# A change to a kernel

A Trainium2 kernel in raw Bass. Each change is traced through the code before it is run; then its result is given, and at the end why.

## The inputs

From the reference program:

~~~python
kernel_name = 'mk_seq_preln_d1_jaxref_r4_b359d8'
~~~

The reference program's inputs, by name, type and shape:

~~~text
L0_attn_x: float32 [16, 512, 256]
L0_attn_W_attn: float32 [256, 768]
L0_attn_b_attn: float32 [768]
L0_attn_W_proj: float32 [256, 256]
L0_attn_b_proj: float32 [256]
L0_ffn_ln_scale: float32 [256]
L0_ffn_ln_bias: float32 [256]
L0_ffn_gate_w: float32 [8, 256]
L0_ffn_Wg: float32 [8, 256, 512]
L0_ffn_Wu: float32 [8, 256, 512]
L0_ffn_Wd: float32 [8, 512, 256]
L0_ffn_sWg: float32 [256, 512]
L0_ffn_sWu: float32 [256, 512]
L0_ffn_sWd: float32 [512, 256]
~~~

## The kernel

This version passes the check below. Parts that the changes do not touch are left out, as marked.

~~~python
from contextlib import ExitStack
import numpy as np
import concourse.bass as bass
from concourse import mybir
F32 = mybir.dt.float32
F32R = mybir.dt.float32r
F16 = mybir.dt.float16
BF16 = mybir.dt.bfloat16
I32 = mybir.dt.int32
ALU = mybir.AluOpType
ACT = mybir.ActivationFunctionType
# ... lines 12 to 18 stand in the diff
MASKED = -1e30
ROWS_AHEAD = 4
# ... lines 21 to 24 left out
    def link(self, engine, instruction):
        instruction.then_inc(self.sem, 1)
        self.n += 1
        engine.wait_ge(self.sem, self.base + self.n)
def some(value):
    return not isinstance(value, int) or value > 0
def build(nc, x, w_attn, b_attn, w_proj, b_proj, ln_scale, ln_bias, gate_w, Wg, Wu, Wd, sWg, sWu, sWd, rope, out):
    NTOK, C = x.shape
    T = 512
    NB = NTOK // T
    NT = T // P
# ... lines 36 to 38 left out
    NG = H // GH
    UN = 5
# ... lines 41 to 43 left out
    E = Wg.shape[0]
    HID = Wg.shape[2]
    TILES = NTOK // P
# ... lines 47 to 64 left out
    with ExitStack() as ctx:
        def sb(name, shape, dt):
            return ctx.enter_context(nc.sbuf_tensor(name, shape, dt))
        ctx_a = ctx.enter_context(ExitStack())
        def sb_a(name, shape, dt):
            return ctx_a.enter_context(nc.sbuf_tensor(name, shape, dt))
        def sem(name):
            return ctx.enter_context(nc.semaphore(name))
        pair_s = ctx.enter_context(nc.psum_tensor("pair_s", [P, 2, 512], F32))
        pair_t = ctx.enter_context(nc.psum_tensor("pair_t", [P, 2, 512], F32))
        bank = [pair_s[:, 0], pair_s[:, 1], pair_t[:, 0], pair_t[:, 1]]
        bank += [ctx.enter_context(nc.psum_tensor(f"bank{i}", [P, 512], F32)) for i in range(4, 8)]
        ps_s, ps_t, ps_o, ps_q, ps_m, ps_y = bank[0:2], bank[2:4], bank[4], bank[5], bank[6], bank[7]
        ident_h = sb("ident_h", [P, P], F16)
        wsh = sb("wsh", [P, SLOT], F16)
        var_all = sb("var_all", [P, TILES], F32)
        early = sb("early", [P, SLOT // 2 + 3 * 256], F32)
        ident = sb("ident", [P, P], F32)
# ... lines 83 to 85 left out
        neghalf = sb("neghalf", [P, 4], F32)
        top = sb("top", [P, 3, 4], F32)
# ... lines 88 to 93 stand in the diff
        lg_s = sb("lg_s", [P, 1], F32)
        gate_t = sb("gate_t", [P, CC, E], F32)
# ... lines 96 to 98 left out
        ones_f = sb("ones_f", [P, P], F32)
        sgb = sb("sgb", [P, 2, E], F32)
# ... lines 101 to 108 left out
        bcol = sb_a("bcol", [P, 4], F32)
        qk_max = sb_a("qk_max", [P, 2], F32)
        qk_top = sb_a("qk_top", [P, 2], F32)
# ... lines 112 to 118 left out
        mv = sb_a("mv", [P, NT, 2], F32)
        rstd = sb_a("rstd", [P, NT], F32)
# ... lines 121 to 177 left out
        zeros = sb("zeros", [P, TILES], F32)
        nblk = sb("nblk", [P, 10, E], F32)
        one_from = sb("one_from", [P, 1], F32)
        slot_f = sb("slot_f", [P, 2, TILES], F32)
        slot_i = sb("slot_i", [P, 2, TILES], I32)
        row_i = sb("row_i", [P, 3, 2, TILES], I32)
        dest_i = sb("dest_i", [P, TILES, 2], I32)
        tok_w = sb("tok_w", [P, TILES, 2, 2], I32)
# ... lines 186 to 199 left out
        ps_x, ps_l = bank[3], bank[5]
        ps_x16 = ps_x[:].bitcast(F16)
        ps_lx = [bank[k][:].bitcast(F16) for k in (0, 1, 4, 6)]
        ps_r = bank[5]
        ps_gate, ps_up, ps_down = (bank[0], bank[2]), (bank[1], bank[7]), (bank[4], bank[6])
        names = ("k_filled const_in w_in x_in0 x_in1 res_in ops0 ops1 qks0 qks1 "
                 "pool_const attn_w qk_topped biascols scales_done "
                 "xn_done shift_done xnT_in xh_done xl_done qk_in qkf_done qkh_done qkl_done v_in v_done "
                 "s_in max_done m_in m_done mrow_in t_in exp_done sel_done pv_in o_done "
                 "ot_in y_done yT_in yT_done pr_in x1_done xb_done "
                 "var_done rstd_done varb_done rstdb_done xf_done hi_done lo_done "
# ... lines 211 to 217 stand in the diff
                 "weights_done pool_passed sp_passed dve_passed").split()
        S = {n: sem(n) for n in names}
# ... lines 220 to 225 left out
        LOADS_AT, FIRST_AT, SCALE_AT, SECOND_AT = 2, 10, 19, 20
# ... lines 227 to 240 left out
        X_BIAS = ((1, 4), (2, 0), (2, 3), (2, 4))
        X1, X1_STATS, X1_VARIANCE = ((3, 4), (1, 1)), ((0, 0), (1, 2)), ((0, 4), (2, 4))
# ... lines 243 to 249 stand in the diff
        def half_lag(j, *tables):
            lag, before = head_lag(PROJ_B, j), PROJ_B[j]
# ... lines 252 to 264 left out
        def batches(engine, body):
            full = dict(cur=True, prev=True, prev2=True, nxt=True, nxt2=True)
# ... lines 267 to 269 left out
            for b in range(3, NB - 3):
                body(b, b % 2, **full)
            body(NB - 3, 1, **full)
            body(NB - 2, 0, **{**full, "nxt2": False})
            body(NB - 1, 1, **{**full, "nxt2": False, "nxt": False})
            body(NB, 0, cur=False, prev=True, prev2=True, nxt=False, nxt2=False)
            body(NB + 1, 1, cur=False, prev=False, prev2=True, nxt=False, nxt2=False)
# ... lines 277 to 285 left out
        DRAIN = [(NB, g, s) for g in range(NG) for s in range(UN)][9:] + [
# ... lines 287 to 315 left out
        def scale_columns(dve, link, r):
# ... lines 317 to 323 left out
            nc.vector.tensor_copy(wsc[:, r, 3:4], wsc[:, r, 0:1]).then_inc(S["wlo_done" if r == 0 else "top_in"], 1)
# ... lines 325 to 327 left out
        def _(sp):
            def load_x(b, par):
                sp.dma_start(x_in[:, par], xv[b]).then_inc(x_loaded[par], 16)
            def store_qk(n, par, j):
                sp.wait_ge(S["qkl_done"], 4 * n + 2 * j + 2)
                sp.sem_inc(S["sp_passed"], 1)
                if some(LOADS * (n - 1)):
                    sp.wait_ge(ops_in[j], LOADS * (n - 1))
                    sp.sem_inc(S["sp_passed"], 1)
# ... lines 337 to 339 left out
            def load_qk(n, par, j, third, a):
                if third == a == 0:
                    sp.wait_ge(qk_stored[j], 32 * n + 32)
                    sp.sem_inc(S["sp_passed"], 1)
                    if some(UN * (4 * (n - 2) + 2 * j + 2)):
                        sp.wait_ge(S["t_in"], UN * (4 * (n - 2) + 2 * j + 2))
                        sp.sem_inc(S["sp_passed"], 1)
# ... lines 347 to 350 left out
            def load_shift(G, par, g):
                sp.wait_ge(S["m_done"], G + 1)
                sp.sem_inc(S["sp_passed"], 1)
# ... lines 354 to 358 left out
            sp.wait_ge(S["pool_const"], 1)
# ... lines 360 to 370 left out
                    for a in range(2):
                        load_qk(0, 0, j, third, a)
# ... lines 373 to 379 stand in the diff
            def store_half(b, j):
                sp.wait_ge(S["lo_done"], 2 * b + j + 1)
                sp.sem_inc(S["sp_passed"], 1)
# ... lines 383 to 385 left out
            def body(b, par, cur, prev, prev2, nxt, nxt2):
                if nxt2:
                    sp.wait_ge(S["xn_done"], b + 1)
                    sp.sem_inc(S["sp_passed"], 1)
                    load_x(b + 2, par)
                for g in range(NG):
                    G = 4 * b + g
                    has1 = (cur or g < 1) and (prev or g >= 1)
                    for s in range(UN):
                        if s == M_SP and has1:
                            load_shift(G - 1, par if g >= 1 else 1 - par, (g - 1) % 4)
                        for j in range(2):
                            late = QK_LOW[2 * j + 1] < QK[2 * j + 1]
                            n, there = (b, cur and prev) if late else (b + 1, nxt)
# ... lines 400 to 402 left out
                            piece = UN * g + s - (UN * QK_LOAD[j][0] + QK_LOAD[j][1])
                            if there and 0 <= piece < 6:
                                load_qk(n, npar, j, piece // 2, piece % 2)
                        if prev and (g, s) == XRES:
                            if some(2 * (b - 1)):
                                sp.wait_ge(S["x1_done"], 2 * (b - 1))
                                sp.sem_inc(S["sp_passed"], 1)
# ... lines 410 to 419 left out
            def logit_rows(q):
                if q < 2:
                    sp.wait_ge(S["xn_done"], NB)
                    sp.wait_ge(S["stats_taken"], NB)
# ... lines 424 to 430 left out
            sp.wait_ge(S["lo_done"], 2 * NB)
            for stored in (*x1_stored, *xhl_stored):
                sp.wait_ge(stored, 16 * NB)
            sp.wait_ge(S["lg_in"], PAIRS)
# ... lines 435 to 466 left out
            for u in range(SH_UNITS):
                if u == LOADS_AT:
                    sp.wait_ge(S["lg_in"], TILES // 2)
                for n in (2 * u, 2 * u + 1):
                    if n + 6 < TILES:
                        rows(n + 6)
                    store(n)
                    if n + ROWS_AHEAD < TILES:
# ... lines 475 to 477 left out
                if u == SH_UNITS - 2:
                    for k in range(3):
                        sp.wait_ge(scattered[k], 32 * len(range(k, TILES, 3)))
# ... lines 481 to 483 left out
        def _(pool):
            link = Count(S["pool_link"])
            nc.gpsimd.memset(wa[:, 2, :], 0.0).then_inc(S["pool_const"], 1)
            link.link(pool, nc.gpsimd.memset(ident[:], 0.0))
            link.link(pool, nc.gpsimd.affine_select(
                out=ident[:], in_=ident[:], compare_op=ALU.not_equal, fill=1.0, base=0,
                pattern=[[-1, P]], channel_multiplier=1))
            nc.gpsimd.tensor_copy(ident_h[:], ident[:])
# ... lines 492 to 497 stand in the diff
                rows = slice(64 * half, 64 * half + 64)
# ... lines 499 to 511 left out
                link.link(pool, nc.gpsimd.affine_select(
                    out=pick[rows, 1, 64:127], in_=pick[rows, 1, 64:127], compare_op=ALU.not_equal, fill=1.0, base=0,
# ... lines 514 to 526 stand in the diff
                if some(32 * n):
                    pool.wait_ge(qk_stored[i // 2], 32 * n)
# ... lines 529 to 533 left out
            def residual_rstd(bp, j):
                pool.wait_ge(S["varb_done"], 2 * bp + j + 1)
                pool.sem_inc(S["pool_passed"], 1)
                nc.gpsimd.tensor_tensor(rstdb[:], mvb[:, :, 1], neghalf[:, 0:2],
                                        ALU.pow).then_inc(S["rstdb_done"], 1)
            def select(G, u, half):
                pool.wait_ge(S["exp_done"], UN * G + u + 1)
                pool.sem_inc(S["pool_passed"], 1)
# ... lines 542 to 552 left out
            def body(b, par, cur, prev, prev2, nxt, nxt2):
                for g in range(NG):
                    G = 4 * b + g
                    has1 = (cur or g < 1) and (prev or g >= 1)
                    has2 = (cur or g < 2) and (prev or g >= 2)
                    for s in range(UN):
                        if s >= LAG - UN and has1:
                            select(G - 1, s + UN - LAG, (g - 1) % 2)
                        elif s < LAG - UN and has2:
                            select(G - 2, s + 2 * UN - LAG, g % 2)
                        for i in range(4):
                            for at, half in ((QK_HIGH[i], qk_high), (QK_LOW[i], qk_low)):
                                if (g, s) == at and at < QK[i] and cur and prev:
# ... lines 566 to 568 left out
                        if prev:
                            for t in range(NT):
                                if (g, s) == X_BIAS[t]:
                                    if t == 0:
                                        pool.wait_ge(S["const_in"], 48)
                                        pool.wait_ge(S["res_in"], 16 * b)
                                        pool.sem_inc(S["pool_passed"], 1)
# ... lines 576 to 578 left out
                        if nxt2:
                            if (g, s) == RSTD:
# ... lines 581 to 590 stand in the diff
                pool.wait_ge(stored, 16 * NB)
            pool.wait_ge(S["lg_in"], PAIRS)
# ... lines 593 to 599 left out
            nc.gpsimd.iota(iota_j[:], [[P, TILES]], base=0, channel_multiplier=0,
                           allow_small_or_imprecise_dtypes=True)
            for k in range(2):
                nc.gpsimd.iota(tok_w[:, :, k, 0], [[P, TILES]], base=0, channel_multiplier=1)
# ... lines 604 to 616 left out
            nc.gpsimd.tensor_tensor(rvar[:, 1], rvar[:, 0], rhalf[:], ALU.pow).then_inc(S["route_rstd"], 1)
# ... lines 618 to 620 left out
            def scatter(t):
                pool.wait_ge(S["u_in"], SCATTERS_AT + 2 * t // 3)
                pool.sem_inc(S["pool_passed"], 1)
                if t > 2:
                    pool.wait_ge(scattered[t % 3], 32 * (t // 3))
                    pool.sem_inc(S["pool_passed"], 1)
                for k in range(2):
# ... lines 628 to 638 stand in the diff
            pool.wait_ge(S["blk_done"], 1)
            def gather(k):
                pool.wait_ge(S["xT_in"], N_SH + k - GATHERED + 1)
                pool.sem_inc(S["pool_passed"], 1)
# ... lines 643 to 646 left out
            def add(k):
                if k > 1:
                    pool.wait_ge(y_added[(k - 2) % ROWS_AHEAD], 16 * ((k - 2) // ROWS_AHEAD) + 16)
                    pool.sem_inc(S["pool_passed"], 1)
                if k > 0:
# ... lines 652 to 655 left out
                    pool.sem_inc(S["pool_passed"], 1)
                pool.wait_ge(S["y_out"], N_SH + k + 1)
                pool.sem_inc(S["pool_passed"], 1)
# ... lines 659 to 664 left out
            for stored in y_stored:
                pool.wait_ge(stored, 16 * (TILES // ROWS_AHEAD))
# ... lines 667 to 675 left out
        def _(act):
            def normalise(n, par, t):
# ... lines 678 to 681 left out
                last = nc.scalar.activation(xn[:, t], x_in[:, par, t], ACT.Identity, bias=shift[:, t:t + 1],
                                            scale=rstd[:, t:t + 1])
# ... lines 684 to 690 left out
            def qk_rows(n, i, src=ps_q):
# ... lines 692 to 694 left out
                nc.scalar.activation(qkf[:, i % 2, :], src[:], ACT.Identity,
                                     bias=bcol[:, i:i + 1]).then_inc(S["qkf_done"], 1)
            def first_high(i):
                act.wait_ge(S["qk_in"], i + 1)
# ... lines 699 to 714 stand in the diff
            def exponentials(G, u, half):
                if u == 0 and some(G - 1):
                    act.wait_ge(S["pv_in"], G - 1)
                act.wait_ge(S["t_in"], UN * G + u + 1)
# ... lines 719 to 721 left out
            def shift_rows(G, half):
# ... lines 723 to 725 left out
                nc.scalar.activation(m_row[:, half], ps_m[0:NT * GH, 0:P], ACT.Copy, scale=1.0 / SHIFT_UNIT
# ... lines 727 to 733 left out
            def body(b, par, cur, prev, prev2, nxt, nxt2):
                for g in range(NG):
                    G = 4 * b + g
                    has1 = (cur or g < 1) and (prev or g >= 1)
                    has2 = (cur or g < 2) and (prev or g >= 2)
                    for s in range(UN):
                        for i in range(4):
                            if cur and prev and (g, s) == QK_ROWS[i] and QK_ROWS[i] < QK[i]:
# ... lines 742 to 744 left out
                        if s >= LAG - UN and has1:
                            exponentials(G - 1, s + UN - LAG, (g - 1) % 2)
                        elif s < LAG - UN and has2:
# ... lines 748 to 775 left out
                        if not cur and prev and (g, s) in PREP_HIGH:
                            m = PREP_HIGH.index((g, s))
                            off, n = MATS[m]
                            act.wait_ge(S["top_in"], 1)
# ... lines 780 to 784 left out
            def take_pair(k, to, src):
                act.wait_ge(S["lxT_in"], k + 1)
                if k > 1:
                    act.wait_ge(S["lg_in"], k - 1)
                else:
                    act.wait_ge(S["xnT_in"], 2 * NB)
                nc.scalar.copy(to[:, 1].rearrange("p t c n -> p (t c n)"), src).then_inc(S["lxt_done1"], 1)
            batches(act, body)
            act.wait_ge(S["lo_done"], 2 * NB)
            act.wait_ge(S["lg_in"], PAIRS)
            def second(e, k):
                off, n = MATS[k]
                act.wait_ge(S["wlo_done"], 3 * e + 1)
                nc.scalar.activation(wbuf[:, e * SLOT + off:e * SLOT + off + n],
                                     wraw[:, e + 1, off // 2:off // 2 + n],
                                     ACT.Copy, scale=wsc[:, 0, k:k + 1]).then_inc(S["whi_done"], 1)
# ... lines 801 to 834 left out
            for stored in y_stored:
                act.wait_ge(stored, 16 * (TILES // ROWS_AHEAD))
# ... lines 837 to 854 left out
        def _(dve):
            link = Count(S["dve_link"])
            def stats(n, par, j):
                if j == 0:
                    dve.wait_ge(x_loaded[par], 8 * n + 16 - 8 * par)
                    if some(n):
                        dve.wait_ge(S["xn_done"], n)
                for t in (2 * j, 2 * j + 1):
                    last = nc.vector.bn_stats(st6[:, t], x_in[:, par, t])
                if j == 1:
                    last.then_inc(S["stats_taken"], 1)
            def variance(n):
                dve.wait_ge(S["stats_taken"], n + 1)
                dve.sem_inc(S["dve_passed"], 1)
                for t in range(NT):
                    last = nc.vector.bn_aggr(mv[:, t], st6[:, t])
                link.link(dve, last)
                nc.vector.tensor_scalar(mv[:, :, 1], mv[:, :, 1], EPS, None,
                                        ALU.add).then_inc(S["var_done"], 1)
            def input_shift(n):
                dve.wait_ge(S["rstd_done"], n + 1)
                nc.vector.scalar_tensor_tensor(out=shift[:], in0=mv[:, :, 0], scalar=-1.0, in1=rstd[:],
                                               op0=ALU.mult, op1=ALU.mult).then_inc(S["shift_done"], 1)
# ... lines 878 to 881 left out
            def first_low(i):
                dve.wait_ge(S["qkf_done"], i + 1)
                nc.vector.scalar_tensor_tensor(out=qkl[:, i, :], in0=QK_BANK[i][:], scalar=bcol[:, i:i + 1],
# ... lines 885 to 896 left out
            def prologue():
# ... lines 898 to 901 left out
                link.link(dve, nc.vector.memset(v_op[:, :, :, :, HD:HD + 1].rearrange(
                    "p a t h d -> p (a t h) d"), 1.0))
# ... lines 904 to 910 stand in the diff
                cosv = cs[:, 0:1, :].broadcast_to([P, 3, 256])
# ... lines 912 to 917 stand in the diff
                link.link(dve, nc.vector.tensor_tensor(od, od, rope_t[:, 0], ALU.add))
                for s in range(2):
                    last = nc.vector.tensor_reduce(qk_max[:, s:s + 1], wa[:, :, 256 * s:256 * s + 256],
                                                   mybir.AxisListType.XY, ALU.max, apply_absolute_value=True)
                last.then_inc(S["attn_w"], 1)
                dve.wait_ge(S["qk_topped"], 1)
                link.link(dve, nc.vector.tensor_scalar(qk_top[:], qk_top[:], 1e-30, None, ALU.max))
                link.link(dve, nc.vector.tensor_scalar(qk_top[:].bitcast(I32), qk_top[:].bitcast(I32),
                                                       0x7F800000, None, ALU.bitwise_and))
                link.link(dve, nc.vector.reciprocal(qk_inv[:], qk_top[:]))
                link.link(dve, nc.vector.tensor_scalar(qk_scale[:], qk_inv[:], 16.0, None, ALU.mult))
                nc.vector.scalar_tensor_tensor(out=exp_scale[:], in0=qk_top[:, 0:1], scalar=1.0 / 256,
                                               in1=qk_top[:, 1:2], op0=ALU.mult, op1=ALU.mult)
                for s in range(2):
# ... lines 932 to 956 stand in the diff
                dve.wait_ge(S["s_in"], UN * G + u + 1)
                if u == 0:
# ... lines 959 to 961 left out
                if u < 2:
                    last = nc.vector.tensor_reduce(dst[:, :, u, 3], pair_s[:], AX_X, ALU.max)
                elif u < 4:
                    c = u - 2
                    nc.vector.tensor_reduce(dst[:, :, c, 2], pair_s[:, :, 0:384], AX_X, ALU.max)
                    last = nc.vector.tensor_reduce(dst[:, :, c, 0], pair_s[:, :, 384:512], AX_X, ALU.max)
                else:
                    last = nc.vector.tensor_reduce(dst[:, :, :, 1],
                                                   pair_s[:].rearrange("p a (c n) -> p a c n", c=2), AX_X, ALU.max)
                last.then_inc(S["max_done"], 1)
# ... lines 972 to 981 left out
            def residual(bp, j):
# ... lines 983 to 987 left out
                nc.vector.tensor_tensor(x1[:, j].rearrange("p t c -> p (t c)"), ps_m[:],
# ... lines 989 to 995 left out
            def residual_variance(bp, j):
                dve.wait_ge(S["x1_taken"], 2 * bp + j + 1)
                dve.sem_inc(S["dve_passed"], 1)
# ... lines 999 to 1019 left out
            def prepare_maxima():
                dve.wait_ge(S["shw_in"], 48)
                dve.wait_ge(S["misc_in"], 48)
                link.link(dve, nc.vector.memset(top[:], 0.0))
                nc.vector.memset(run3[:], 0.0)
                nc.vector.tensor_reduce(top[:, 1, 0:3], shared_raw.rearrange("p (m n) -> p m n", m=3), AX_X,
# ... lines 1026 to 1028 left out
                        last = nc.vector.tensor_scalar(gs_t[:, CC * k + c], gate_t[:, c], lns[:, k, c:c + 1], None,
                                                       ALU.mult)
# ... lines 1031 to 1038 stand in the diff
                link.link(dve, nc.vector.tensor_scalar(gate_hl[:, 0], gs_t[:, 0:CC], wsc[:, 2, 0:1], None,
                                                       ALU.mult))
# ... lines 1041 to 1046 stand in the diff
            def prepare_low(m):
                off, n = MATS[m]
                dve.wait_ge(S["shsplit_done"], m + 1)
                nc.vector.scalar_tensor_tensor(out=wsh[:, off + n:off + 2 * n],
                                               in0=shared_raw[:, off // 2:off // 2 + n],
                                               scalar=wsc[:, 1, m:m + 1], in1=wsh[:, off:off + n],
                                               op0=ALU.mult, op1=ALU.subtract).then_inc(S["gprep"], 1)
            def body(b, par, cur, prev, prev2, nxt, nxt2):
                for g in range(NG):
                    G = 4 * b + g
                    for s in range(UN):
                        if cur:
# ... lines 1059 to 1066 left out
                        if nxt2:
                            for j in range(2):
                                if (g, s) == STATS[j]:
                                    stats(b + 2, par, j)
                            if (g, s) == VARIANCE:
                                variance(b + 2)
                            if (g, s) == SHIFT:
                                input_shift(b + 2)
# ... lines 1075 to 1083 left out
                            rows(bp, j)
                        for j, bp in halves_here((g, s), LOW, b, prev, prev2):
# ... lines 1086 to 1093 stand in the diff
                        if k < PAIRS and k % 2 == 0:
                            take_pair(k, xtl, ps_lx[0])
            def take_pair(k, to, src):
                dve.wait_ge(S["lxT_in"], k + 1)
                if k > 1:
                    dve.wait_ge(S["lg_in"], k - 1)
                else:
                    dve.wait_ge(S["xnT_in"], 2 * NB)
# ... lines 1102 to 1104 left out
            ranks = ps_r[:].rearrange("p (t e) -> p t e", e=E)
            inclt = incl[:].rearrange("p e t -> p t e")
            def per_tile(v):
                return v.unsqueeze(2).broadcast_to([P, TILES, E])
            def per_expert(v):
                return v.unsqueeze(1).broadcast_to([P, TILES, E])
            def step(instruction):
                link.link(dve, instruction)
            def route_logits():
                dve.wait_ge(S["route_rstd"], 1)
                dve.wait_ge(S["lg_in"], TILES // 2)
# ... lines 1116 to 1118 left out
                step(V.tensor_tensor(lg[:], lg[:], per_expert(sgb[:, 1]), ALU.add))
            def largest(k, src):
                step(V.tensor_reduce(m12[:, k], src[:], AX_X, ALU.max))
# ... lines 1122 to 1124 left out
            def one_hot(k):
                step(V.tensor_reduce(rw[:, 0], tmp[:], AX_X, ALU.min))
# ... lines 1127 to 1184 left out
            def place():
# ... lines 1186 to 1219 left out
            dve.wait_ge(S["lo_done"], 2 * NB)
            for stored in (*x1_stored, *xhl_stored):
                dve.wait_ge(stored, 16 * NB)
            dve.wait_ge(S["lg_in"], PAIRS)
# ... lines 1224 to 1228 left out
            def first(e, k):
# ... lines 1230 to 1236 left out
                nc.vector.sem_inc(S["wmax_done"], 1)
            def second(e, k):
                off, n = MATS[k]
                dve.wait_ge(S["whi_done"], 3 * e + k + 1)
                nc.vector.scalar_tensor_tensor(
# ... lines 1242 to 1244 left out
                    op0=ALU.mult, op1=ALU.subtract).then_inc(S["wlo_done"], 1)
# ... lines 1246 to 1270 left out
            for u in range(SH_UNITS):
# ... lines 1272 to 1279 left out
                    result(2 * u - 1)
                for stage in AFTER.get(u, ()):
# ... lines 1282 to 1289 stand in the diff
            result(TILES - 2)
            result(TILES - 1)
# ... lines 1292 to 1300 left out
            def routed(u, first, slot, turn, sizes):
# ... lines 1302 to 1311 left out
        def _(pe):
# ... lines 1313 to 1353 left out
                    last.then_inc(S["v_in"], 1)
            def prologue():
# ... lines 1356 to 1368 stand in the diff
                    for t in range(2):
                        project_v(0, j, t, V_BANK[j])
                for i in range(2, 4):
# ... lines 1372 to 1377 stand in the diff
                    pe.wait_ge(S["max_done"], UN * G + u)
                def mm(pair, q, lo, start):
# ... lines 1380 to 1402 left out
            def maxima(b, G, g):
                pe.wait_ge(S["max_done"], UN * G)
# ... lines 1405 to 1412 left out
            def shifted(G, par, gg, u):
                if u == 0:
                    pe.wait_ge(S["mrow_in"], MROWS * (G + 1))
                if some(UN * G + u):
                    pe.wait_ge(S["exp_done"], UN * G + u)
# ... lines 1418 to 1433 left out
            def mix(G, gg, vpar, nb, piece):
# ... lines 1435 to 1439 left out
                pe.wait_ge(S["sel_done"], UN * G + (2, 4, 4, 5)[piece])
# ... lines 1441 to 1469 left out
            def project_out(b, g, bp, j, t, tail):
                if t == 0:
                    pe.wait_ge(S["yT_done"], 2 * bp + j + 1)
                    pe.wait_ge(S["m_done"], 4 * NB if tail else 4 * b + g)
# ... lines 1474 to 1480 left out
            def body(b, par, cur, prev, prev2, nxt, nxt2):
                for g in range(NG):
                    G = 4 * b + g
                    has1 = (cur or g < 1) and (prev or g >= 1)
                    has2 = (cur or g < 2) and (prev or g >= 2)
                    for s in range(UN):
                        if cur:
                            scores(b, par, G, g, s)
                        if s >= LAG - UN and has1:
                            shifted(G - 1, par if g >= 1 else 1 - par, (g - 1) % 4, s + UN - LAG)
                        elif s < LAG - UN and has2:
                            shifted(G - 2, par if g >= 2 else 1 - par, (g - 2) % 4, s + 2 * UN - LAG)
# ... lines 1493 to 1512 left out
                        for j, bp in heads_here((g, s), PROJ, b, prev, prev2):
# ... lines 1514 to 1519 stand in the diff
                                for c in range(CC):
                                    last = nc.tensor.matmul(bank[0][:, E * k:E * (k + 1)], ones_f[:],
                                                            gs_t[:, CC * k + c], start=(c == 0), stop=(c == CC - 1))
                            last.then_inc(S["gsum"], 1)
                        k = drain_slot(b, g, s)
                        if k < PAIRS:
                            transpose_pair(k, lrow[:, k // 2 % 2], lrow_loaded[k // 2 % 2], 16 * (k // 4) + 16,
                                           ps_lx[k % 2])
                        if 0 < k <= PAIRS:
                            logits(k - 1, xtl)
            def transpose_pair(k, source, loaded, arrived, to):
                pe.wait_ge(loaded, arrived)
                if k < 2:
                    pe.wait_ge(S["gprep"], 2)
                    pe.wait_ge(S["max_done"], UN * 4 * NB)
# ... lines 1535 to 1542 left out
            def logits(k, rows):
                pe.wait_ge(S[f"lxt_done{k % 2}"], k // 2 + 1)
                if k == 0:
                    pe.wait_ge(S["top_in"], 2)
                    pe.wait_ge(S["qkl_done"], 4 * NB)
                    pe.wait_ge(S["v_done"], 2 * NB)
# ... lines 1549 to 1552 left out
                last.then_inc(S["lg_in"], 1)
            batches(pe, body)
            pe.wait_ge(S["lo_done"], 2 * NB)
            for stored in (*x1_stored, *xhl_stored):
                pe.wait_ge(stored, 16 * NB)
# ... lines 1558 to 1603 left out
            def routed(u, first, slot, turn, sizes):
# ... lines 1605 to 1610 left out
                if after:
                    pe.reg_load(offset[1 - par], unit_off[0:1, bass.ds(u + 1, 1)])
                    unit_rows(u + (SH_UNITS + 1), row_gathered, [place_of(slot, turn, n + t) for t in range(after)])
                if before:
                    unit_down(u + (SH_UNITS - 1), 1 - par, before, first + (N_SH - before), at(offset_down))
            def place_of(slot, turn, step):
                here, count = slot_of(slot, turn, step)
# ... lines 1618 to 1621 left out
            pe.wait_ge(S["gprep"], 4)
            for u in range(SH_UNITS):
# ... lines 1624 to 1634 left out
                    unit_down(u - 1, 1 - u % 2, 2, 2 * u - 2, None)
                if u == TOTALS_AT:
# ... lines 1637 to 1642 stand in the diff
                                     ).then_inc(S["ranks_in"], 1)
            unit_down(SH_UNITS - 1, (SH_UNITS - 1) % 2, 2, TILES - 2, None)
            pe.wait_ge(S["wlo_done"], 3 * E + 1)
# ... lines 1646 to 1677 left out
~~~

## The check

Each version is built for the chip and then run in the instruction-level simulator with its race detector on. The run must end, and the outputs must be finite and agree with the reference within bounds. A version can fail by a data race, a semaphore race, a deadlock, NaN or inf, wrong values, a read of memory that it has not written, or a refusal by the build. The simulator fills memory that was never written with NaN and refuses most reads of bytes that still belong to an earlier tile.

## Change 1, to the kernel above

~~~diff
--- before.py
+++ after.py
@@ -12,7 +12,6 @@
 AX_X = mybir.AxisListType.X
 RMAX = bass.bass_isa.ReduceOp.max
 P = 128
-BEFORE_MAX = 28
 EPS = 1e-5
 X_SCALE = 2048.0
 SHIFT_UNIT = 32768.0
@@ -88,6 +87,7 @@
         inv = sb("inv", [P, 3, 4], F32)
         wsc = sb("wsc", [P, 3, 4], F32)
         run3 = sb("run3", [P, 3], F32)
+        peak = sb("peak", [8, 1 + 8], F32)
         silu_s = sb("silu_s", [P, 2], F32)
         h_s = sb("h_s", [P, 2], F32)
         y_s = sb("y_s", [P, 2], F32)
@@ -211,7 +211,7 @@
                  "x1_out0 x1_out1 xhl_out0 xhl_out1 dve_link pool_link "
                  "shw_in shsplit_done misc_in bconst row_in0 row_in1 row_in2 row_in3 row_in4 row_in5 row_in6 row_in7 rowg0 rowg1 rowg2 rowg3 rowg4 rowg5 rowg6 rowg7 x1t_in0 x1t_in1 x1t_in2 x1t_in3 w_exp "
                  "xT_in xt_done g_in sg_done u_in h_done hh_done hl_done yp_in y_out "
-                 "y_st0 y_st1 y_st2 y_st3 lg_in top_in topped wmax_done whi_done wlo_done gprep gsum "
+                 "y_st0 y_st1 y_st2 y_st3 lg_in top_in topped wmax_done whi_done wlo_done gprep gsum peak_in peak_out "
                  "stats_taken x1_taken route_var route_rstd exp_in exp_out sel_ready totals_in totals_taken ranks_in slots_done "
                  "zero_st scattered0 scattered1 scattered2 rows_in blk_done added0 added1 added2 added3 spare_st "
                  "lrow_in0 lrow_in1 lrow_in2 lxT_in lxt_done0 lxt_done1 row_w_done "
@@ -243,7 +243,7 @@
         RSTD_B, ROWS = ((0, 4), (3, 0)), ((1, 3), (3, 1))
         HIGH, LOW = ((1, 4), (3, 1)), ((2, 0), (3, 3))
         XRES, ROWS_OUT = (1, 2), ((2, 2), (3, 4))
-        PREP_MAX, PREP_TOP, PREP_SCALE, PREP_SUM = (0, 4), (1, 0), (1, 1), (1, 1)
+        PREP_MAX, PREP_TOP, PREP_SPREAD, PREP_SCALE, PREP_SUM, PREP_TAKE = (0, 4), (1, 0), (1, 1), (1, 1), (1, 3), (1, 4)
         PREP_HIGH, PREP_LOW = ((1, 2), (1, 3), (1, 4)), ((1, 3), (1, 4), (2, 0))
         def head_lag(table, j):
             return 0 if table[j] >= O_T[0] else 1
@@ -373,7 +373,7 @@
             sp.dma_start(gate_t[:], gate_w).then_inc(S["misc_in"], 16)
             sp.dma_start(lns[:, 0], ln_scale).then_inc(S["misc_in"], 16)
             sp.dma_start(lns[:, 1], ln_bias).then_inc(S["misc_in"], 16)
-            sp.wait_ge(S["scales_done"], 1)
+            sp.wait_ge(S["scales_done"], 2)
             for k, (src, n) in enumerate(((sWg, HID), (sWu, HID), (sWd, C))):
                 sp.dma_start(shared_raw[:, k * CC * HID:(k + 1) * CC * HID].rearrange("p (c n) -> p c n", n=n),
                              src.rearrange("(c p) n -> p c n", p=P)).then_inc(S["shw_in"], 16)
@@ -492,6 +492,14 @@
             nc.gpsimd.memset(one[:], 1.0)
             nc.gpsimd.memset(ones_f[:], 1.0)
             nc.gpsimd.memset(neghalf[:], -0.5).then_inc(S["pool_const"], 1)
+            def input_rstd(n):
+                pool.wait_ge(S["var_done"], n + 1)
+                pool.sem_inc(S["pool_passed"], 1)
+                nc.gpsimd.tensor_tensor(rstd[:], mv[:, :, 1], neghalf[:], ALU.pow).then_inc(S["rstd_done"], 1)
+            pool.wait_ge(S["pool_const"], 2)
+            input_rstd(0)
+            pool.wait_ge(S["attn_w"], 1)
+            nc.gpsimd.partition_all_reduce(qk_top[:], qk_max[:], P, RMAX).then_inc(S["qk_topped"], 1)
             link.link(pool, nc.gpsimd.memset(mask[:], 0.0))
             link.link(pool, nc.gpsimd.memset(pick[:], 0.0))
             for half in range(2):
@@ -514,13 +522,6 @@
                     pattern=[[-1, 63]], channel_multiplier=1))
             nc.gpsimd.sem_inc(S["pool_const"], 1)
             pool.wait_ge(S["pool_const"], 3)
-            def input_rstd(n):
-                pool.wait_ge(S["var_done"], n + 1)
-                pool.sem_inc(S["pool_passed"], 1)
-                nc.gpsimd.tensor_tensor(rstd[:], mv[:, :, 1], neghalf[:], ALU.pow).then_inc(S["rstd_done"], 1)
-            input_rstd(0)
-            pool.wait_ge(S["attn_w"], 1)
-            nc.gpsimd.partition_all_reduce(qk_top[:], qk_max[:], P, RMAX).then_inc(S["qk_topped"], 1)
             input_rstd(1)
             def qk_high(n, i):
                 pool.wait_ge(S["qkf_done"], 4 * n + i + 1)
@@ -581,10 +582,6 @@
                                 input_rstd(b + 2)
                         for j, bp in halves_here((g, s), RSTD_B, b, prev, prev2):
                             residual_rstd(bp, j)
-                        if not cur and prev and (g, s) == PREP_TOP:
-                            pool.wait_ge(S["gprep"], 1)
-                            nc.gpsimd.partition_all_reduce(top[:, 1:3, :], top[:, 1:3, :], P, RMAX
-                                                           ).then_inc(S["topped"], 1)
             batches(pool, body)
             pool.wait_ge(S["lo_done"], 2 * NB)
             for stored in (*x1_stored, *xhl_stored):
@@ -628,11 +625,7 @@
                     pool.indirect_dma_start(
                         out=tok_d, out_offset=bass.IndirectOffsetOnAxis(ap=dest_i[:, t, k:k + 1], axis=0),
                         in_=tok_w[:, t, k, :], in_offset=None).then_inc(scattered[t % 3], 16)
-            for t in range(BEFORE_MAX):
-                scatter(t)
-            pool.wait_ge(S["wmax_done"], 3 * E)
-            nc.gpsimd.partition_all_reduce(top[:, 0, 0:3], run3[:], P, RMAX).then_inc(S["topped"], 1)
-            for t in range(BEFORE_MAX, TILES):
+            for t in range(TILES):
                 scatter(t)
             pool.wait_ge(S["rows_in"], 16)
             pool.wait_ge(S["spare_st"], 32)
@@ -699,16 +692,17 @@
                 nc.scalar.activation(qkh[:, i, :], QK_BANK[i][:], ACT.Identity,
                                      bias=bcol[:, i:i + 1]).then_inc(S["qkf_done"], 1)
             def prologue():
-                act.wait_ge(S["pool_const"], 3)
                 for t in range(NT):
                     normalise(0, 0, t)
                 for c in range(2):
                     xn_high(0, c, XN_BANK[c])
-                act.wait_ge(S["scales_done"], 1)
-                for i in range(4):
+                act.wait_ge(S["scales_done"], 2)
+                for i in range(2):
                     first_high(i)
                 for t in range(NT):
                     normalise(1, 1, t)
+                for i in range(2, 4):
+                    first_high(i)
             prologue()
             exp_by = act.alloc_register("exp_by")
             act.reg_load(exp_by, exp_scale[0:1, 0:1].bitcast(I32))
@@ -904,7 +898,6 @@
                 stats(0, 0, 0)
                 stats(0, 0, 1)
                 variance(0)
-                input_shift(0)
                 dve.wait_ge(S["w_in"], 48)
                 ev = wa[:, :, 0:512].rearrange("p k (i e) -> p k i e", e=2)[:, :, :, 0]
                 od = wa[:, :, 0:512].rearrange("p k (i e) -> p k i e", e=2)[:, :, :, 1]
@@ -912,6 +905,7 @@
                 sinv = cs[:, 1:2, :].broadcast_to([P, 3, 256])
                 nc.vector.tensor_tensor(rope_t[:, 0], ev, sinv, ALU.mult)
                 link.link(dve, nc.vector.tensor_tensor(rope_t[:, 1], od, sinv, ALU.mult))
+                input_shift(0)
                 nc.vector.tensor_tensor(ev, ev, cosv, ALU.mult)
                 link.link(dve, nc.vector.tensor_tensor(od, od, cosv, ALU.mult))
                 nc.vector.tensor_tensor(ev, ev, rope_t[:, 1], ALU.subtract)
@@ -932,25 +926,26 @@
                     w_s = wa[:, :, 256 * s:256 * s + 256]
                     last = nc.vector.tensor_scalar(w_s, w_s, qk_scale[:, s:s + 1], None, ALU.mult)
                 last.then_inc(S["attn_w"], 1)
-                dve.wait_ge(S["biascols"], 1)
-                nc.vector.tensor_copy(bcol[:], ps_m[:, 0:4])
+                dve.wait_ge(S["attn_w"], 2)
                 link.link(dve, nc.vector.tensor_copy(wah[:], wa[:, 0:2, :]))
                 nc.vector.tensor_tensor(wal[:], wa[:, 0:2, :], wah[:].bitcast(F32),
                                         ALU.subtract).then_inc(S["scales_done"], 1)
+                dve.wait_ge(S["biascols"], 1)
+                nc.vector.tensor_copy(bcol[:], ps_m[:, 0:4]).then_inc(S["scales_done"], 1)
             def prologue_qkv():
                 dve.wait_ge(S["const_in"], 48)
                 for c in range(2):
                     xn_low(0, c, XN_BANK[c])
+                stats(1, 1, 0)
+                stats(1, 1, 1)
+                variance(1)
                 for i in range(2):
                     first_low(i)
+                input_shift(1)
                 for j in range(2):
                     values(0, 0, j, V_BANK[j])
                 for i in range(2, 4):
                     first_low(i)
-                stats(1, 1, 0)
-                stats(1, 1, 1)
-                variance(1)
-                input_shift(1)
             prologue()
             prologue_qkv()
             def row_max(G, g, u):
@@ -1031,8 +1026,14 @@
                 link.link(dve, last)
                 nc.vector.tensor_reduce(top[:, 2, 0:1], gs_t[:, 0:CC], mybir.AxisListType.XY, ALU.max,
                                         apply_absolute_value=True).then_inc(S["gprep"], 1)
+            def peaks(n, turn, place):
+                dve.wait_ge(S["peak_in"], turn)
+                link.link(dve, nc.vector.tensor_reduce(peak[0:n, 0:1], place[0:n, 0:P], AX_X, ALU.max))
+                nc.vector.tensor_scalar(peak[0:n, 1:1 + n], ident[0:n, 0:n], peak[0:n, 0:1], None, ALU.mult
+                                        ).then_inc(S["peak_out"], 1)
             def prepare_scales():
                 dve.wait_ge(S["topped"], 1)
+                link.link(dve, nc.vector.tensor_copy(top[:, 1:3].rearrange("p r k -> p (r k)"), bank[1][:, P:P + 8]))
                 scale_columns(dve, link, 1)
                 power_scale(dve, link, 2)
                 nc.vector.tensor_scalar(lg_s[:], top[:, 2, 0:1], 2.0 ** -25, None, ALU.mult)
@@ -1041,6 +1042,7 @@
                 nc.vector.scalar_tensor_tensor(out=gate_hl[:, 1], in0=gs_t[:, 0:CC], scalar=wsc[:, 2, 0:1],
                                                in1=gate_hl[:, 0], op0=ALU.mult, op1=ALU.subtract
                                                ).then_inc(S["top_in"], 1)
+            def prepare_sums():
                 dve.wait_ge(S["gsum"], 1)
                 link.link(dve, nc.vector.tensor_copy(sgb[:], bank[0][:, 0:2 * E].rearrange("p (k e) -> p k e",
                                                                                            k=2)))
@@ -1086,8 +1088,12 @@
                             low(bp, j)
                         if not cur and prev and (g, s) == PREP_MAX:
                             prepare_maxima()
+                        if not cur and prev and (g, s) == PREP_TOP:
+                            peaks(8, 1, bank[1])
                         if not cur and prev and (g, s) == PREP_SCALE:
                             prepare_scales()
+                        if not cur and prev and (g, s) == PREP_TAKE:
+                            prepare_sums()
                         if not cur and prev and (g, s) in PREP_LOW:
                             prepare_low(PREP_LOW.index((g, s)))
                         k = drain_slot(b, g, s)
@@ -1282,8 +1288,11 @@
                     stage()
                 for e, k in expert_parts(u, FIRST_AT, 3):
                     first(e, k)
+                if u == SCALE_AT - 1:
+                    peaks(3, 2, ps_r)
                 if u == SCALE_AT:
                     dve.wait_ge(S["topped"], 2)
+                    link.link(dve, nc.vector.tensor_copy(top[:, 0, 0:3], ps_r[:, P:P + 3]))
                     scale_columns(dve, link, 0)
                 for e, k in expert_parts(u, SECOND_AT, 2):
                     second(e, k)
@@ -1356,13 +1365,13 @@
                 for c in range(2):
                     transpose_xn(0, c, XN_BANK[c])
                 pe.wait_ge(S["attn_w"], 2)
-                pe.wait_ge(S["pool_const"], 3)
+                pe.wait_ge(S["pool_const"], 2)
                 for i in range(4):
                     col = 256 * (i % 2) + P * (i // 2)
                     last = nc.tensor.matmul(ps_m[:, i:i + 1], wa[0:1, 2, col:col + P], one[0:1, :],
                                             start=True, stop=True)
                 last.then_inc(S["biascols"], 1)
-                pe.wait_ge(S["scales_done"], 1)
+                pe.wait_ge(S["scales_done"], 2)
                 for i in range(2):
                     project_qk(0, i, QK_BANK[i])
                 for j in range(2):
@@ -1372,6 +1381,8 @@
                     project_qk(0, i, QK_BANK[i])
             prologue()
             def scores(b, par, G, g, u):
+                if G == u == 0:
+                    pe.wait_ge(S["pool_const"], 3)
                 if u == 0 and g % 2 == 0:
                     pe.wait_ge(ops_in[g // 2], LOADS * (b + 1))
                 if some(UN * G + u):
@@ -1514,6 +1525,15 @@
                             project_out(b, g, bp, j, 0, not cur)
                         for j, bp in heads_here((g, s), PROJ_B, b, prev, prev2):
                             project_out(b, g, bp, j, 1, not cur)
+                        if not cur and prev and (g, s) == PREP_TOP:
+                            pe.wait_ge(S["gprep"], 1)
+                            pe.wait_ge(S["max_done"], UN * 4 * NB)
+                            nc.tensor.transpose(bank[1][0:8, 0:P], top[:, 1:3].rearrange("p r k -> p (r k)"), ident[:]
+                                                ).then_inc(S["peak_in"], 1)
+                        if not cur and prev and (g, s) == PREP_SPREAD:
+                            pe.wait_ge(S["peak_out"], 1)
+                            nc.tensor.matmul(bank[1][:, P:P + 8], ones_f[0:8, :], peak[0:8, 1:9], start=True, stop=True
+                                             ).then_inc(S["topped"], 1)
                         if not cur and prev and (g, s) == PREP_SUM:
                             pe.wait_ge(S["top_in"], 2)
                             for k in range(2):
@@ -1637,6 +1657,13 @@
                     pe.wait_ge(S["sel_ready"], 1)
                     nc.tensor.matmul(ps_r[:], ones_b[:], sel[:].rearrange("p t e -> p (t e)"), start=True, stop=True
                                      ).then_inc(S["totals_in"], 1)
+                if u == SCALE_AT - 1:
+                    pe.wait_ge(S["wmax_done"], 3 * E)
+                    nc.tensor.transpose(ps_r[0:3, 0:P], run3[:], ident[:]).then_inc(S["peak_in"], 1)
+                if u == SCALE_AT:
+                    pe.wait_ge(S["peak_out"], 2)
+                    nc.tensor.matmul(ps_r[:, P:P + 3], ones_f[0:3, :], peak[0:3, 1:4], start=True, stop=True
+                                     ).then_inc(S["topped"], 1)
                 if u == RANKS_AT:
                     pe.wait_ge(S["totals_taken"], 1)
                     nc.tensor.matmul(ps_r[:], before_b[:], sel[:].rearrange("p t e -> p (t e)"), start=True, stop=True
~~~

### Trace

**Step 1. Hunks in order.**
- `BEFORE_MAX` removed; `peak` [8, 9] F32 added (36 bytes per partition); semaphores `peak_in`, `peak_out` added.
- Slot table: `PREP_SPREAD` (1,1) new, `PREP_SUM` moves from (1,1) to (1,3), `PREP_TAKE` (1,4) new.
- SP, ACT and PE wait for `scales_done` 2 instead of 1.
- Pool: `input_rstd(0)` and the `qk_top` reduce move ahead of `mask` and `pick`; both later `partition_all_reduce` calls go; the scatters become one loop.
- ACT prologue: the `pool_const` 3 wait goes; `normalise(1, 1, t)` moves between `first_high(1)` and `first_high(2)`.
- DVE prologue: `input_shift(0)` later; `bcol` copy after `wal`, with a second `scales_done`; `stats(1)`, `variance(1)`, `input_shift(1)` earlier.
- DVE tail: `peaks`, a copy from `bank[1]`, and `prepare_sums` split out of `prepare_scales`, run at `PREP_TAKE`; `peaks(3, 2, ps_r)` and a copy from `ps_r`.
- PE: `pool_const` waits 2 (prologue) and 3 (first `scores`); transpose and spread matmul on `bank[1]`, later on `ps_r` (`bank[5]`).

**Step 2. Constants on Pool.** Are `ident`, `one` and `ones_f` complete where they are read at `pool_const` 2? Increment 1 is the `wa` memset, increment 2 the `neghalf` memset, issued after `one` and `ones_f`. The Trainium skill gives GpSimd as strict FIFO per Q7 core, each core owning fixed partitions, and an instruction completes only when all eight cores are done. So 2 implies the earlier ones. `pool.wait_ge(S["pool_const"], 2)` closes `neghalf` for `input_rstd(0)`.

**Step 3. ACT without its wait.** PE's `transpose_xn` needs the identity, and ACT no longer waits for 3. `normalise` reads `shift` and `rstd`; `input_shift` waits `rstd_done` 1, which Pool raises after its own wait for 2. If `normalise` waits `shift_done` in the left-out lines, the identity is ordered before the transposes through that chain. `mask` and `pick` are covered by `if G == u == 0: pe.wait_ge(S["pool_const"], 3)`, the first item of the first body trip.

**Step 4. Prologue cycle?** Pool waits `var_done` 1, then `attn_w` 1. DVE reaches `variance(0)`, the rope products, `input_shift(0)` (needs `rstd_done` 1, given by then), then `attn_w` 1. `qk_topped` follows, then `attn_w` 2, `wal`, then `biascols` from PE, which needs `attn_w` 2 and `pool_const` 2. DVE then makes `scales_done` 2. No loop. `wah` reads `wa` after `dve.wait_ge(S["attn_w"], 2)`.

**Step 5. Batch 1 moved up.** `stats(1,1,0)` waits `xn_done` 1, so `normalise(0)` has finished with `rstd` and `shift`. `variance(1)` overwrites `mv` after `input_shift(0)`, whose wait for `rstd_done` 1 also ends Pool's read of `mv`. `first_low(0)` and `first_low(1)` need `qkf_done` 1 and 2, which ACT gives before `normalise(1)`; `input_shift(1)` needs `rstd_done` 2, which Pool gives after `pool_const` 3. ACT then resumes with `first_high(2)`. `first_low` reads `bcol` after a `qkf_done` that follows `scales_done` 2. It runs through.

**Step 6. `peaks` arithmetic.** `top[:, 1:3]` is 8 columns, all written by `memset(top[:], 0.0)` first. The transpose gives [8, 128] in `bank[1]` columns 0..127. The reduce fills `peak[0:8, 0:1]`, linked; the next instruction builds a diagonal in `peak[0:8, 1:9]`. `ones_f[0:8, :]` transposed times it gives [128, 8], each column one maximum, in columns 128..135. All operands start at partition 0, so no quadrant mix. DVE copies after `topped` 1. `peak_in` 1 and `peak_out` 1 alternate. The values and order hold.

**Step 7. `bank[1]` against its neighbours.** Earlier use is `pair_s[:, 1]` by row maxima; PE waits `max_done` of `UN * 4 * NB` before the transpose. Next use is `ps_lx[1]`, written by `transpose_pair(1)`, which waits `gprep` 2. `gprep` 1 is `prepare_maxima`; `gprep` 2 is `prepare_low(0)` at DVE (1,3), after `prepare_scales` at (1,1) has copied `bank[1]`. Closed by that wait.

**Step 8. `bank[0]` under the new slots.** Writers: the gsum matmuls into `bank[0][:, E * k:E * (k + 1)]`, and `transpose_pair` with `ps_lx[k % 2]`, where `ps_lx[0]` is `bank[0]`. Reader: `tensor_copy(sgb[:], bank[0][:, 0:2 * E]...)`. Is the read ordered before the first transpose?

`DRAIN` begins with the list of (NB, g, s) from entry 9 on. With UN = 5, entry 9 is g = 1, s = 4. So the printed list gives k = 0 at (1,4), in the trip b = NB where `not cur and prev` holds.

Before: `prepare_scales` at DVE (1,1) ended with the `gsum` wait and the `sgb` copy, linked. `prepare_low(0)` at (1,3) came afterwards on the same engine, so `gprep` 2 certified the copy.

After, on DVE: (1,1) `prepare_scales`, `top_in` 2; (1,3) `prepare_low(0)`, `gprep` 2; (1,4) `prepare_sums`, waiting `gsum`, reading `bank[0]`; then `prepare_low(1)`, `gprep` 3.

After, on PE: (1,3) waits `top_in` 2, gsum matmuls into `bank[0]`, `gsum` 1; (1,4) `transpose_pair(0)` waits `lrow_loaded[0]` at 16, `gprep` 2 and `max_done`, then writes `bank[0]`.

`gprep` reaches 2 before `prepare_sums`, and does not depend on `gsum` at all: `prepare_low(0)` waits only `shsplit_done` 1, from ACT's `PREP_HIGH` at (1,2).

**Step 9. Does another wait order them?** `max_done` was full before this trip. `lrow_loaded[0]` is SP's row load, whose printed conditions are `xn_done` and `stats_taken`. After `prepare_sums` DVE's printed releases are `gprep` 3 and its `take_pair(0)`, which itself waits `lxT_in` 1. A PE wait for either is absent: the printed `if k < 2:` names 2. The `sgb` copy increments only DVE's own link semaphore. Lines 1535 to 1542 and other PE work at (1,4) are left out; they are unchanged by the diff, and the old code needed nothing beyond `gprep` 2 for this copy.

So the PE write to `bank[0]` and the DVE read of it are unordered. The Trainium skill states that a TensorE write and a VectorE read in one bank and quadrant together are a collision, even on disjoint columns. If the transpose lands first, `sgb` also takes wrong data.

**Step 10. Remaining places.** `ps_r` at `SCALE_AT - 1` = 18 and 19: PE waits `wmax_done` 3·E and `peak_out` 2, DVE waits `peak_in` 2 and `topped` 2. `run3` is finished by `wmax_done`. Whether the totals and ranks reads of `bank[5]` lie clear depends on left-out stage constants. The removed Pool reduces leave no orphan wait: `topped` 1 and 2 now come from PE.

**Step 11. Weighing.** The prologue reorder and the `bank[1]` exchange hold. The `sgb` read moved behind the `gprep` increment that used to cover it, so `transpose_pair(0)` can overwrite `bank[0]` with nothing ordering the two. A race detector should report that whatever the timing. The forecast is a data race on PSUM `bank[0]`; the only escape would be a cover in the left-out lines.

Verdict before the run: it fails with a data race (chance of passing: 8 in 100).

### Result

The version failed with a data race.

~~~text
PsumBankConflict: PSUM bank conflict (core 0): PE WRITE(pair_s) and the earlier DVE READ(pair_s) both use PSUM bank 0, partitions 0-31, and nothing orders them: the earlier instruction is DVE instruction #1172 and engine PE is only synchronized with DVE instructions through #1171.
Prior Instruction I-11980 : DVE TensorCopy wait:S[gsum]>=1 out=[dt.float32@sgb_set:[[16, 128], [1, 16]]] in=[dt.float32@pair_s_set:[[1024, 128], [1, 16]]]  update:S[dve_link]++1
Current Instruction I-20952 :  PE Matmult wait:S[max_done]>=320 out=[dt.float16@pair_s_set:[[2048, 128], [1, 128]]] in=[dt.float16@ident_h_set:[[128, 128], [1, 128]], dt.float16@x_in_set:[[4096, 128], [1, 128]]] start_tensor_calc=True stop_tensor_calc=True is_transpose=True tile_size=(128, 128) tile_position=(0, 0) 
~~~

## Trying a fix

Steps 8 and 9 found this: DVE instruction #1172 is the `sgb` TensorCopy after `gsum`, and PE I-20952 is `transpose_pair(0)` into bank 0. `gprep` 2 precedes that copy; `gprep` 3, from `prepare_low(1)`, follows it and its link wait. PE must wait for 3.

~~~diff
--- before.py
+++ after.py
@@ -1551,5 +1551,5 @@
                 pe.wait_ge(loaded, arrived)
                 if k < 2:
-                    pe.wait_ge(S["gprep"], 2)
+                    pe.wait_ge(S["gprep"], 3)
                     pe.wait_ge(S["max_done"], UN * 4 * NB)
                 elif k < PAIRS:
~~~

DVE runs `prepare_sums` and then `prepare_low(1)` in slot (1,4), so `gprep` 3 certifies the `sgb` copy. No cycle shows: `gsum` comes from PE at (1,3), `shsplit_done` 2 likely from ACT at (1,3), and DVE takes pair 0 only afterwards. The new slots keep their places. The remaining risk is the later exchange in `ps_r` around `SCALE_AT`, which the stopped run may not have reached and whose stage constants are left out. Chance of passing: 86 in 100.

The patched version passed the check.

The run confirms that `gprep` 3 orders the `sgb` copy before the transposes; the patched version was not run on a chip. It cures the fault but adds order: the first two transposes also wait for `prepare_low(1)` and `shsplit_done` 2, whose place at (1,3) was a guess at left-out lines. "PE must wait for 3" is too strong: `PREP_TAKE` at (1,3) would put the copy before `prepare_low(0)`, so that `gprep` 2 would cover it again; that form was not run.

## Why change 1 failed

The deciding rule is in the Trainium skill's PSUM page: a TensorE write and a VectorE read in one bank and quadrant at once raise `PSUM_COLLISION`, and the read mostly gets wrong data. Before the change the copy ended `prepare_scales` at (1,1), so the old `gprep` wait covered it. On hardware the result can be wrong when the two overlap; if the transpose lands first, `sgb` is wrong.

The trace in hindsight. The forecast was right, and steps 8 and 9 decided it. The first result settles the doubt of step 9: lines 1535 to 1542 hold no covering wait. Step 3 rested on a left-out wait ("if `normalise` waits `shift_done`"), step 10 on left-out stage constants. The patched version leaves the prologue and the `ps_r` exchange alone and passes, so the check found no fault there. It does touch the next writer of `bank[1]`: `transpose_pair(1)` now waits for `gprep` 3 as well. Step 7 holds by the code, since DVE copies `bank[1]` before it runs `prepare_low(0)`, but the passing run does not test `gprep` 2 alone there. Step 2 is wrong that each Q7 core owns fixed partitions: in a compute instruction the cores are counted from the operand's start partition. Its conclusion stands, because each core takes the instructions in order and the counted one completes only when all eight are done.

To carry over. When a read of a PSUM bank moves later on its engine, check that the increment the bank's next writer waits for still comes after the read; here `gprep` 2 no longer did.
